# A change to a kernel

A Trainium2 kernel in raw Bass. Each change is traced through the code before it is run; then its result is given, and at the end why.

## The inputs

From the reference program:

~~~python
kernel_name = 'mk_recurrent_d2_jaxref_r8_8f3f67'
~~~

The reference program's inputs, by name, type and shape:

~~~text
L0_attn_w: float32 [4, 512, 128]
L0_attn_Wq: float32 [128, 128]
L0_attn_Wk: float32 [128, 128]
L0_attn_Wv: float32 [128, 128]
L0_attn_Wr: float32 [128, 128]
L0_attn_u_bias: float32 [16, 8]
L0_attn_v_bias: float32 [16, 8]
L0_ffn_w_gate: int32 [384, 128]
L0_ffn_w_up: int32 [384, 128]
L0_ffn_w_down: int32 [128, 384]
L1_attn_Wqkv: float32 [384, 128]
L1_attn_bqkv: float32 [384]
L1_attn_Wproj: float32 [128, 128]
L1_attn_bproj: float32 [128]
L1_ffn_Wr: float32 [128, 8]
L1_ffn_Wi: float32 [8, 128, 128]
L1_ffn_Wo: float32 [8, 128, 128]
~~~

## The kernel

This version passes the check below. Parts that the changes do not touch are left out, as marked.

~~~python
from contextlib import ExitStack
import numpy as np
import concourse.bass as bass
from concourse import mybir
from concourse.alu_op_type import AluOpType as ALU
ACT = mybir.ActivationFunctionType
AX = mybir.AxisListType
F32 = mybir.dt.float32
BF16 = mybir.dt.bfloat16
F16 = mybir.dt.float16
I32 = mybir.dt.int32
P = 128
NB, L, D = 4, 512, 128
H, DH = 16, 8
TPB = L // P
T = NB * TPB
HID = 384
E_CNT, TOPK = 8, 2
SCALE = 1.0 / float(np.sqrt(np.float32(DH)))
DEQ = 1.0 / 127.0
EPS = 1e-5
BIG = 1e30
G_TOP = 2.0 ** 14
P_TOP = 2.0 ** 12
SPLITS = 3
VW = SPLITS * (DH + 1)
ROWS = SPLITS * SPLITS * DH
T_LAG, LOW_LAG, V_LAG = 3, 4, 5
WIDE = L + P
WQ, WV, WK, WG, WU, WD, WI, WP, WQKV = 0, 1, 2, 3, 6, 9, 12, 20, 21
WBLOCKS = 24
QKVR = 3 * D + E_CNT
def tables():
    freq = (1.0 / 10000.0 ** (np.arange(0, D, 2, dtype=np.float64) / D)).astype(np.float32).astype(np.float64)
    f = np.repeat(freq, 2)[:, None]
    odd = (np.arange(D) % 2)[:, None]
    def waves(pos):
        return np.where(odd, np.cos(f * pos), np.sin(f * pos))
    key = np.arange(L, dtype=np.float64)[None, :]
    turn = f * (key - (L - 1))
    low = waves(key)
    up = waves(key - (2 * L - 1))
    cos_t = np.cos(turn)
    sin_t = np.where(odd, -np.sin(turn), np.sin(turn))
    rot = np.stack([np.concatenate([cos_t[:, c:c + L // 2], sin_t[:, c:c + L // 2]], 1) for c in (0, L // 2)], 1)
    mask = np.zeros((P, TPB, WIDE), np.float32)
    for tile in range(TPB):
        q = tile * P + np.arange(P)[:, None]
        k = np.arange(L)[None, :]
        bad = np.where(k < (tile + 1) * P, k > q, k < q + 2)
        mask[:, tile, :L][bad] = -BIG
        kd = tile * P + np.arange(P)[None, :]
        mask[:, tile, L:][kd < q + 2] = -BIG
    tri = np.tile((np.arange(E_CNT)[None, :] < np.arange(E_CNT)[:, None]).astype(np.float32).reshape(1, -1), (P, 1))
    last = np.zeros((P, T), np.float32)
    last[P - 1, TPB - 1::TPB] = BIG
    small = np.concatenate([np.eye(P, dtype=np.float32), tri, last], 1)
    def halves(a):
        hi = a.astype(np.float16)
        return np.stack([hi, (a - hi.astype(np.float64)).astype(np.float16)], 2)
    return {
# ... lines 62 to 66 left out
def build(nc, w, Wq, Wk, Wv, Wr, u_bias, v_bias, w_gate, w_up, w_down,
          Wqkv, bqkv, Wproj, bproj, Wr1, Wi, Wo, c_small, c_waves, c_rot, c_mask, out):
    ctx = ExitStack()
    with ctx:
        def sb(name, shape, dt=F32):
            return ctx.enter_context(nc.sbuf_tensor(name, shape, dt))
        def sem(name):
            return ctx.enter_context(nc.semaphore(name))
        qv_parts = nc.dram_tensor("qv_parts", (H, NB, SPLITS, DH, L), BF16, kind="Internal").ap()
        qu_parts = nc.dram_tensor("qu_parts", (H, NB, SPLITS, DH, L), BF16, kind="Internal").ap()
        k_parts = nc.dram_tensor("k_parts", (H, NB, 5, DH, L), BF16, kind="Internal").ap()
        wr_parts = nc.dram_tensor("wr_parts", (H, 5, DH, 2 * D), BF16, kind="Internal").ap()
# ... lines 79 to 91 left out
        small = sb("small", [P, P + E_CNT * E_CNT + T])
        ident = small[:, 0:P]
        tri = small[:, P:P + E_CNT * E_CNT]
        last_key = small[:, P + E_CNT * E_CNT:]
        waves = sb("waves", [P, 2, 2, L], F16)
        rot = sb("rot", [P, 2, L])
        mask = sb("mask", [P, TPB, WIDE])
        ub_col = sb("ub_col", [P, 1])
        vb_col = sb("vb_col", [P, 1])
        ub_row = sb("ub_row", [P, D])
        b_row = sb("b_row", [P, QKVR])
        bp_row = sb("bp_row", [P, D])
        arena = sb("arena", [P, 3 * NB * SPLITS * L // 2])
        parts = arena[:, :].bitcast(BF16).rearrange("p (a b s n) -> p a b s n", a=3, b=NB, s=SPLITS)
        qkv = arena[:, 0:T * QKVR].rearrange("p (t c) -> p t c", t=T)
        rest = sb("rest", [P, 2, L])
        v_parts = sb("v_parts", [P, T, H, VW], BF16)
        v_now = sb("v_now", [P, 2, D])
        norms = sb("norms", [P, 2])
        reach = sb("reach", [P, 1])
        sigma = sb("sigma", [P, 1])
        scale_in = sb("scale_in", [P, 1])
        scale_neg = sb("scale_neg", [P, 1])
        ones = sb("ones", [P, P])
        v_next = sb("v_next", [P, T, D])
        neg_s = sb("neg_s", [P, H, T])
        shift = sb("shift", [P, H, T])
        ffn = sb("ffn", [P, T, D])
        o_all = sb("o_all", [P, T, H, DH + 1])
        qu_st = sb("qu_st", [ROWS, 2, L], BF16)
        qv_st = sb("qv_st", [ROWS, 2, L], BF16)
        k_st = sb("k_st", [ROWS, 2, L], BF16)
        wr_st = sb("wr_st", [ROWS, 2 * D], BF16)
        work = sb("work", [P, 8708])
        def area(at, *shape):
            n = int(np.prod(shape))
            names = "abcd"[:len(shape)]
            return work[:, at:at + n].rearrange(f"p ({' '.join(names)}) -> p {' '.join(names)}",
                                                **dict(zip(names, shape)))
        turned_g = area(0, 2, L)
        g_sum = area(1024, 2, L // 2)
        s_sb = area(1536, 4, WIDE)
        prob = area(4096, 4, WIDE)
        probT = area(6656, 2, L).bitcast(F16).rearrange("p a (s n) -> p a s n", s=2)
        g_sb = area(7680, 2, 2 * L // 2 + 2).bitcast(F16).rearrange("p a (s n) -> p a s n", s=2)
        peak = sb("peak", [P, 2])
        pace = sb("pace", [P, 2])
        bank = [ctx.enter_context(nc.psum_tensor(f"bank{i}", [P, 2, 512], F32)) for i in range(4)]
        def B(i):
            return bank[i // 2][:, i % 2, :]
        in_x = [sem(f"in_x{i}") for i in range(2)]
        in_w0, in_wint, in_w1, in_small, in_tab, in_bias, in_b1 = (
            sem(n) for n in ("in_w0", "in_wint", "in_w1", "in_small", "in_tab", "in_bias", "in_b1"))
        block = ctx.enter_context(nc.Block())
        S = {}
        def s_(name):
            if name not in S:
                S[name] = sem(name)
            return S[name]
        names = ["cast", "g_sum", "norm_in", "norm", "reach_in", "reach", "sigma", "v_split", "hi_done", "dve_self", "sd", "xn_ready", "turned_a", "evac_v", "evac_a", "proj", "part1", "part_done",
                 "scr", "wr_done", "init", "tok", "vt", "qk", "neg", "gu", "th", "hT", "down", "th2", "ffn_ready",
                 "g_done", "g_rot", "g_ready", "scored", "maxed", "shifted", "exped", "merged", "turned", "evaced",
                 "pvd", "o_evac", "e1_in", "e1", "x2_ready", "sd2", "xn2", "turned_b", "evac_b", "qkvd", "qkvb",
                 "wcd", "wcb", "moed", "moes", "lmax", "lexp", "pmax", "pexp", "attn", "attnT", "attnTs", "pj",
                 "res", "gth", "fin", "stored"]
        for n in names:
            s_(n)
        ld = [sem(f"ld{i}") for i in range(2)]
        ldqv = [sem(f"ldqv{i}") for i in range(2)]
        ld_wr = sem("ld_wr")
        xr = w.rearrange("b (i p) c -> p (b i) c", p=P)
        outr = out.rearrange("b (i p) c -> p (b i) c", p=P)
        fills_a = [(0, "w", 0)] + [(i, "x", i - 1) for i in range(1, 5)] + [(i, "w", i - 4) for i in range(5, 10)]
        dve_fills = [f for f, _, _ in fills_a if f % 2 == 1]
        act_fills = [f for f, _, _ in fills_a if f % 2 == 0]
        def after_a(eng, f):
            if f % 2:
                eng.wait_ge(S["evac_v"], dve_fills.index(f) + 1)
            else:
                eng.wait_ge(S["evac_a"], act_fills.index(f) + 1)
        prod0 = area(0, T, D)
        tq = area(2048, 2, D)
        s_next = work[:, 2304:2560]
        th = area(2560, 3, L)
        hg = area(4096, 2, L)
        hTt = area(5120, 3, L)
        th2 = area(6656, 2, L)
        e1d = work[:, 0:H * T]
        e1 = work[:, 256:256 + H * T]
        num = area(512, 2, L)
        den = area(1536, 2, TPB * H)
        prod1 = area(2048, 2048)
        sc = area(4096, NB, NB, TPB * H)
        pr = area(5120, NB, NB, TPB * H)
        smax = area(6144, NB, TPB * H)
        ssum = area(6400, NB, TPB * H)
        gate = area(6656, T, E_CNT)
        rank = area(6784, T, E_CNT)
        rsum = area(6912, T)
        lg = area(6928, T, E_CNT)
        gt = area(2048, T, E_CNT * E_CNT)
        eq = area(3072, T, E_CNT * E_CNT)
        moe_tmp = area(2048, 2, E_CNT * D)
        attn = v_next
        attnT = ffn[:, :, :].rearrange("p t c -> p (t c)")
# ... lines 197 to 200 left out
        def _(sp):
# ... lines 202 to 215 left out
            def piece(scr, h, b, lo, hi):
                at = scr[h:h + 1, b] if isinstance(h, int) else scr[bass.ds(h, 1), b]
                return at[:, lo:hi].rearrange("a s d n -> (a s d) n")
            def load_qv(h, b, base):
                if base is not None:
                    sp.wait_ge(S["g_done"], base)
                for r in range(SPLITS):
                    rows = slice(r * SPLITS * DH, (r + 1) * SPLITS * DH)
                    sp.dma_start(qv_st[rows, b % 2, :], piece(qv_parts, h, b, 0, 3)).then_inc(ldqv[b % 2], 16)
            def load_quk(h, b, base):
                if base is not None:
                    sp.wait_ge(S["scored"], base)
                for r in range(SPLITS):
                    rows = slice(r * SPLITS * DH, (r + 1) * SPLITS * DH)
                    sp.dma_start(qu_st[rows, b % 2, :], piece(qu_parts, h, b, 0, 3)).then_inc(ld[b % 2], 16)
                    sp.dma_start(k_st[rows, b % 2, :], piece(k_parts, h, b, r, r + 3)).then_inc(ld[b % 2], 16)
            def load_wr(h, base):
                if base is not None:
                    sp.wait_ge(S["g_done"], base)
                at = wr_parts[h:h + 1] if isinstance(h, int) else wr_parts[bass.ds(h, 1)]
                for r in range(SPLITS):
                    rows = slice(r * SPLITS * DH, (r + 1) * SPLITS * DH)
                    sp.dma_start(wr_st[rows, :], at[:, r:r + 3].rearrange("a s d n -> (a s d) n")).then_inc(ld_wr, 16)
# ... lines 239 to 259 left out
        def _(pool):
# ... lines 261 to 279 left out
            for b in range(NB):
                for kind, (scr, n) in enumerate(((qv_parts, 3), (qu_parts, 3), (k_parts, 5))):
                    pool.wait_ge(S["part_done"], 2 + 3 * b + kind)
                    for s in range(n):
                        pool.dma_start(scr[:, b, s], parts[:, kind, b, s % 3, :]).then_inc(S["scr"], 16)
            def rotate(n, par, half, free):
                pool.wait_ge(S["g_rot"], n + 1)
                if free is not None:
                    pool.wait_ge(S["scored"], free)
                cols = slice(half * 256, half * 256 + 256)
                pool.tensor_tensor(g_sum[:, half, :], turned_g[:, half, 0:256], turned_g[:, half, 256:512],
                                   ALU.add).then_inc(S["g_sum"], 1)
                pool.tensor_tensor(g_sb[:, par, 0, cols], turned_g[:, half, 0:256], turned_g[:, half, 256:512],
                                   ALU.add).then_inc(S["g_sum"], 1)
                pool.wait_ge(S["g_sum"], 2 * n + 2)
                pool.tensor_tensor(g_sb[:, par, 1, cols], g_sum[:, half, :], g_sb[:, par, 0, cols],
                                   ALU.subtract).then_inc(S["g_ready"], 1)
            def merge(U, i):
                pool.wait_ge(S["exped"], U + 1)
                cols = slice(i * P, i * P + P)
                pool.tensor_tensor(prob[:, i, cols], prob[:, i, cols], prob[:, i, L:WIDE],
                                   ALU.add).then_inc(S["merged"], 1)
            def head(h, first, last):
                for b in range(NB):
                    for i in range(TPB):
                        if i in (1, 2) and not (last and b == NB - 1):
                            half = i - 1
                            n = h * 8 + 2 * (b + 1) + half
                            free = None if first and b == 0 else h * 16 + 4 * b
                            rotate(n, (b + 1) % 2, half, free)
                        merge(h * 16 + 4 * b + i, i)
            pool.wait_ge(S["ffn_ready"], NB)
            pool.memset(g_sb[:, :, :, L:], 0.0).then_inc(S["init"], 1)
            rotate(0, 0, 0, None)
            rotate(1, 0, 1, None)
            head(0, True, False)
            with pool.Fori(1, H - 1) as h:
                head(h, False, False)
            head(H - 1, False, True)
        @block.scalar
        def _(act):
# ... lines 321 to 325 left out
            for f, what, n in fills_a:
                if f % 2 == 0:
                    act.wait_ge(S["turned_a"], f + 1)
                    dst = wT[:, n * 512:(n + 1) * 512] if what == "w" else xnT[:, n * 512:(n + 1) * 512]
                    act.activation(dst, B(f % 8), ACT.Copy).then_inc(S["evac_a"], 1)
            act.wait_ge(in_w0, 64)
            act.wait_ge(S["cast"], 5)
            act.activation(wr_s[:, 0, :], wr_nat[:, :, :], ACT.Copy).then_inc(S["part1"], 1)
            act.wait_ge(S["sigma"], 1)
            for b in range(NB):
                for kind in range(3):
                    act.wait_ge(S["proj"], 2 * b + (1 if kind < 2 else 2))
                    src = B(2 * b + (kind == 2))
                    if kind < 2:
                        act.activation(parts[:, kind, b, 0, :], src, ACT.Identity,
                                       bias=(vb_col, ub_col)[kind][:, 0:1]).then_inc(S["part1"], 1)
                    else:
                        act.activation(parts[:, kind, b, 0, :], src, ACT.Copy).then_inc(S["part1"], 1)
            for t in range(T):
                act.wait_ge(S["tok"], t + 1)
                if t >= 2:
                    act.wait_ge(S["v_split"], t - 1)
                act.activation(v_now[:, t % 2, :], B(t % 8)[:, 128:256], ACT.Copy).then_inc(S["vt"], 1)
                act.activation(v_next[:, t, :], B(t % 8)[:, 256:384], ACT.Copy).then_inc(S["vt"], 1)
            for b in range(NB):
                for k in range(3):
                    j = 3 * b + k
                    act.wait_ge(S["gu"], j + 1)
                    if j >= 3:
                        act.wait_ge(S["hT"], j - 2)
                    act.activation(th[:, j % 3, :], B(2 * k), ACT.Tanh, scale=DEQ / 2).then_inc(S["th"], 1)
                act.wait_ge(S["down"], b + 1)
                if b >= 2:
                    act.wait_ge(S["ffn_ready"], b - 1)
                act.activation(th2[:, b % 2, :], B(6 + b % 2), ACT.Tanh, scale=DEQ ** 3 / 4).then_inc(S["th2"], 1)
            def evacuate(U, par, first):
                act.wait_ge(S["turned"], U + 1)
                if not first:
                    act.wait_ge(S["pvd"], U - 1)
                act.activation(probT[:, par, 0, :], B(4 + par), ACT.Copy, scale=P_TOP).then_inc(S["hi_done"], 1)
            def head(h, first):
                for b in range(NB):
                    for i in range(TPB):
                        u = 4 * b + i
                        U = h * 16 + u
                        act.wait_ge(S["shifted"], U + 1)
                        if not (first and u < 4):
                            act.wait_ge(S["turned"], U - 3)
                        bias = shift[:, h, u:u + 1] if isinstance(h, int) else shift[:, bass.ds(h, 1), u:u + 1]
                        act.activation(prob[:, i, :], s_sb[:, i, :], ACT.Exp, bias=bias,
                                       scale=scale_in[:, 0:1]).then_inc(S["exped"], 1)
                        if not (first and u < T_LAG):
                            evacuate(U - T_LAG, (u - T_LAG) % 2, first and u < T_LAG + 2)
            head(0, True)
            with act.Fori(1, H) as h:
                head(h, False)
            for back in range(T_LAG, 0, -1):
                evacuate(H * 16 - back, back % 2, False)
            act.wait_ge(S["e1_in"], 1)
            act.activation(e1, e1d, ACT.Exp).then_inc(S["e1"], 1)
            act.wait_ge(S["x2_ready"], T)
            act.activation(rstd[:, :], mean_var[:, :, 1], ACT.Sqrt, bias=eps_col[:, 0:1]).then_inc(S["sd2"], 1)
            for n in range(NB):
                act.wait_ge(S["turned_b"], n + 1)
                act.activation(xnT[:, n * L:(n + 1) * L], B(n), ACT.Copy).then_inc(S["evac_b"], 1)
            for n in range(2):
                act.wait_ge(S["wcd"], n + 1)
                act.activation(wc[:, 4 * n:4 * n + 4, :].rearrange("p e c -> p (e c)"), B(n), ACT.Copy).then_inc(S["wcb"], 1)
            act.wait_ge(S["lmax"], 1)
            act.activation(lg, lg, ACT.Exp).then_inc(S["lexp"], 1)
            act.wait_ge(S["pmax"], 1)
            act.activation(pr, sc, ACT.Exp, scale=SCALE).then_inc(S["pexp"], 1)
            for n in range(NB):
                act.wait_ge(S["attnT"], n + 1)
                act.activation(attnT[:, n * L:(n + 1) * L], B(n % 2), ACT.Copy).then_inc(S["attnTs"], 1)
            for n in range(NB):
                act.wait_ge(S["moes"], 4 * n + 4)
                act.activation(th_moe[:, n, :], moe[:, 4 * n:4 * n + 4, :].rearrange("p t c -> p (t c)"), ACT.Tanh,
                               scale=0.5).then_inc(S["gth"], 1)
        @block.vector
        def _(dve):
            c = [0]
            def link(ins):
                c[0] += 1
                ins.then_inc(S["qk"], 1)
                dve.wait_ge(S["qk"], c[0])
            dve.wait_ge(in_w0, 64)
            for k, src in enumerate((w_nat[:, WQ, :], wr_nat[:, 0, :])):
                dve.tensor_tensor_reduce(rest[:, k, 0:D], src, src, 1.0, 0.0, ALU.mult, ALU.add, norms[:, k:k + 1])\
                    .then_inc(S["norm_in"], 1)
            for half in range(2):
                dve.wait_ge(in_x[half], 16)
                for t in range(8 * half, 8 * half + 8):
                    dve.bn_stats(stats[:, t, :], x[:, t, :]).then_inc(S["dve_self"], 1)
            for t in range(T):
# ... lines 421 to 489 left out
                link(dve.tensor_copy(v2, vn))
                dve.tensor_tensor(v3, vn, v2, ALU.subtract).then_inc(S["v_split"], 1)
            dve.wait_ge(S["neg"], T)
            link(dve.tensor_reduce(s_next, prod0.rearrange("p t (h d) -> p (t h) d", d=DH), AX.X, ALU.add))
            dve.wait_ge(in_small, 16)
            link(dve.tensor_scalar(s_next, s_next, scale_neg[:, 0:1], None, ALU.mult))
            link(dve.tensor_tensor(neg_s[:, :, :].rearrange("p h t -> p t h"),
                                   s_next.rearrange("p (t h) -> p t h", h=H),
                                   last_key.unsqueeze(2).to_broadcast([P, T, H]), ALU.add))
            for b in range(NB):
                for k in range(3):
                    j = 3 * b + k
                    dve.wait_ge(S["th"], j + 1)
                    link(dve.scalar_tensor_tensor(out=hg[:, j % 2, :], in0=th[:, j % 3, :], scalar=1.0, in1=B(2 * k),
                                                  op0=ALU.add, op1=ALU.mult))
                    if b >= 1:
                        dve.wait_ge(S["down"], b)
                    dve.tensor_tensor(hTt[:, k, :], B(2 * k + 1), hg[:, j % 2, :], ALU.mult).then_inc(S["hT"], 1)
                dve.wait_ge(S["th2"], b + 1)
                dve.scalar_tensor_tensor(out=ffn[:, 4 * b:4 * b + 4, :].rearrange("p t c -> p (t c)"), in0=th2[:, b % 2, :],
                                         scalar=1.0, in1=B(6 + b % 2), op0=ALU.add, op1=ALU.mult).then_inc(S["ffn_ready"], 1)
            def rotate(n, half, first):
                dve.wait_ge(S["g_done"], n + 1)
                if not first:
                    dve.wait_ge(S["g_ready"], n - 1)
                dve.tensor_tensor(turned_g[:, half, :], B(6), rot[:, half, :], ALU.mult).then_inc(S["g_rot"], 1)
            def o_evacuate(h, b, n):
                dve.wait_ge(S["pvd"], 4 * n + 4)
                dst = o_all[:, 4 * b:4 * b + 4, h, :] if isinstance(h, int) else o_all[:, 4 * b:4 * b + 4, bass.ds(h, 1), :]
                src = B(7)[:, 0:4 * VW].rearrange("p (i s d) -> p i d s", i=4, s=SPLITS)
                if not isinstance(h, int):
                    dst = dst.rearrange("p i a d -> p i (a d)")
                dve.tensor_reduce(dst, src, AX.X, ALU.add).then_inc(S["o_evac"], 1)
            def low_half(U, par, first):
                dve.wait_ge(S["hi_done"], U + 1)
                dve.scalar_tensor_tensor(out=probT[:, par, 1, :], in0=B(4 + par), scalar=P_TOP, in1=probT[:, par, 0, :],
                                         op0=ALU.mult, op1=ALU.subtract).then_inc(S["evaced"], 1)
            def head(h, first, last):
                for b in range(NB):
                    for i in range(TPB):
                        u = 4 * b + i
                        U = h * 16 + u
                        par = u % 2
                        if i in (1, 2) and not (last and b == NB - 1):
                            rotate(h * 8 + 2 * (b + 1) + i - 1, i - 1, False)
                        if i == V_LAG - TPB and not (first and b < 2):
                            if b >= 2:
                                o_evacuate(h, b - 2, h * 4 + b - 2)
                            else:
                                o_evacuate(h - 1, b + 2, h * 4 + b - 2)
                        dve.wait_ge(S["scored"], U + 1)
                        if not (first and u < 4):
                            dve.wait_ge(S["exped"], U - 3)
                        dve.memset(pace[:, par:par + 1], 0.0)
                        dve.tensor_tensor_reduce(s_sb[:, i, :], bank[par][:, :, :].rearrange("p a c -> p (a c)")[:, 0:WIDE],
                                                 mask[:, i, :], 1.0, -3e38, ALU.add, ALU.max,
                                                 peak[:, par:par + 1]).then_inc(S["maxed"], 1)
                        if not (first and u < LOW_LAG):
                            low_half(U - LOW_LAG, (u - LOW_LAG) % 2, first)
                        dve.wait_ge(S["maxed"], U + 1)
                        if isinstance(h, int):
                            dst, oth = shift[:, h, u:u + 1], neg_s[:, h, u:u + 1]
                        else:
                            dst = shift[:, bass.ds(h, 1), u:u + 1].rearrange("p a c -> p (a c)")
                            oth = neg_s[:, bass.ds(h, 1), u:u + 1].rearrange("p a c -> p (a c)")
                        dve.scalar_tensor_tensor(out=dst, in0=peak[:, par:par + 1], scalar=scale_neg[:, 0:1], in1=oth,
                                                 op0=ALU.mult, op1=ALU.min).then_inc(S["shifted"], 1)
            dve.wait_ge(in_tab, 48)
            rotate(0, 0, True)
            rotate(1, 1, True)
            head(0, True, False)
            with dve.Fori(1, H - 1) as h:
                head(h, False, False)
            head(H - 1, False, True)
            o_evacuate(H - 1, NB - 2, H * 4 - 2)
            for back in range(LOW_LAG, 0, -1):
                low_half(H * 16 - back, back % 2, False)
            o_evacuate(H - 1, NB - 1, H * 4 - 1)
            link(dve.tensor_tensor(e1d, shift[:, :, :].rearrange("p h t -> p (h t)"),
                                   neg_s[:, :, :].rearrange("p h t -> p (h t)"), ALU.subtract))
            dve.sem_inc(S["e1_in"], 1)
            dve.wait_ge(S["e1"], 1)
            dve.wait_ge(S["o_evac"], NB * H)
            link(dve.tensor_scalar(e1, e1, P_TOP, None, ALU.mult))
            e1v = e1.rearrange("p (h t) -> p t h", h=H)
            for n in range(NB):
                ts = slice(4 * n, 4 * n + 4)
                nm = num[:, n % 2, :]
                nm4 = nm.rearrange("p (t h d) -> p t h d", t=4, h=H)
                dn = den[:, n % 2, :].rearrange("p (t h) -> p t h", h=H)
                link(dve.tensor_tensor(dn, o_all[:, ts, :, DH], e1v[:, ts, :], ALU.add))
                link(dve.reciprocal(dn, dn))
                for i in range(4):
                    t = 4 * n + i
                    row = nm4[:, i]
                    link(dve.tensor_tensor(row, v_next[:, t, :].rearrange("p (h d) -> p h d", d=DH),
                                           e1v[:, t, :].unsqueeze(2).to_broadcast([P, H, DH]), ALU.mult))
                    link(dve.tensor_tensor(row, o_all[:, t, :, 0:DH], row, ALU.add))
                    link(dve.tensor_tensor(row, row, dn[:, i, :].unsqueeze(2).to_broadcast([P, H, DH]), ALU.mult))
                link(dve.tensor_tensor(nm, nm, ffn[:, ts, :].rearrange("p t c -> p (t c)"), ALU.mult))
                xs = x[:, ts, :].rearrange("p t c -> p (t c)")
                link(dve.scalar_tensor_tensor(out=xs, in0=nm, scalar=DEQ ** 3 / 4, in1=xs, op0=ALU.mult, op1=ALU.add))
                for t in range(4 * n, 4 * n + 4):
                    link(dve.bn_stats(stats[:, t, :], x[:, t, :]))
                    dve.bn_aggr(mean_var[:, t, :], stats[:, t, :]).then_inc(S["x2_ready"], 1)
            dve.wait_ge(S["sd2"], 1)
            link(dve.reciprocal(rstd[:, :], rstd[:, :]))
            for t in range(T):
                dve.tensor_scalar(xn[:, t, :], x[:, t, :], mean_var[:, t, 0:1], rstd[:, t:t + 1],
                                  ALU.subtract, ALU.mult).then_inc(S["xn2"], 1)
# ... lines 600 to 624 left out
            for n in range(NB):
                qn = qkv[:, 4 * n:4 * n + 4, 0:D].unsqueeze(1).to_broadcast([P, NB, TPB, D])
                kn = qkv[:, :, D:2 * D].rearrange("p (m i) c -> p m i c", m=NB)
                link(dve.tensor_tensor(prod1.rearrange("p (m i c) -> p m i c", m=NB, i=TPB), qn, kn, ALU.mult))
                link(dve.tensor_reduce(sc[:, n, :, :].rearrange("p m x -> p (m x)"),
                                       prod1.rearrange("p (a d) -> p a d", d=DH), AX.X, ALU.add))
            link(dve.tensor_reduce(smax, sc.rearrange("p n m x -> p n x m"), AX.X, ALU.max))
            for n in range(NB):
                link(dve.tensor_tensor(sc[:, n], sc[:, n], smax[:, n, :].unsqueeze(1).to_broadcast([P, NB, TPB * H]), ALU.subtract))
            dve.sem_inc(S["pmax"], 1)
            dve.wait_ge(S["pexp"], 1)
            link(dve.tensor_reduce(ssum, pr.rearrange("p n m x -> p n x m"), AX.X, ALU.add))
            link(dve.reciprocal(ssum, ssum))
            for n in range(NB):
                link(dve.tensor_tensor(pr[:, n], pr[:, n], ssum[:, n, :].unsqueeze(1).to_broadcast([P, NB, TPB * H]), ALU.mult))
                vn = qkv[:, :, 2 * D:3 * D].rearrange("p t (h d) -> p t h d", d=DH)
                link(dve.tensor_tensor(prod1.rearrange("p (t h d) -> p t h d", t=T, h=H),
# ... lines 642 to 668 left out
        def _(pe):
# ... lines 670 to 673 left out
            for f, what, n in fills_a:
# ... lines 675 to 687 left out
                for j in range(4):
                    src = w_nat[:, 4 * n + j, :] if what == "w" else xn[:, 4 * n + j, :]
                    ins = pe.transpose(B(f % 8)[:, j * P:(j + 1) * P], src, ident)
                ins.then_inc(S["turned_a"], 1)
            for f in range(10):
                after_a(pe, f)
# ... lines 694 to 710 left out
            for b in range(NB):
# ... lines 712 to 718 left out
                if b >= 2:
                    pe.wait_ge(S["ffn_ready"], b - 1)
                for i in range(TPB):
                    for k in range(3):
                        ins = pe.matmul(B(6 + b % 2)[:, i * P:(i + 1) * P], hTt[:, k, i * P:(i + 1) * P],
                                        wT[:, (WD + k) * D:(WD + k + 1) * D], start=(k == 0), stop=(k == 2))
                ins.then_inc(S["down"], 1)
            def turn(n, par, half, first):
                if not first:
                    pe.wait_ge(S["g_rot"], n)
                cols = slice(half * 256, half * 256 + 256)
                pe.matmul(B(6)[:, 0:256], wr_st[:, 0:D], qv_st[:, par, cols], start=True, stop=True)
                pe.matmul(B(6)[:, 256:512], wr_st[:, D:2 * D], qv_st[:, par, cols], start=True, stop=True)\
                    .then_inc(S["g_done"], 1)
            def scores(U, par, spar, i, first):
                if not first:
                    pe.wait_ge(S["maxed"], U - 1)
                main, extra = bank[par][:, 0, :], bank[par][:, 1, 0:P]
                qu = qu_st[:, spar, i * P:(i + 1) * P]
                pe.matmul(main, qu, k_st[:, spar, :], start=True, stop=False)
                pe.matmul(extra, qu, k_st[:, spar, i * P:(i + 1) * P], start=True, stop=False)
                edge = (i + 1) * P
                for n, (pg, pw) in enumerate(((0, 0), (0, 1), (1, 0))):
                    g_low = g_sb[:, spar, pg, i * P:(i + 1) * P]
                    g_up = g_sb[:, spar, pg, i * P + 1:(i + 1) * P + 1]
                    done = n == 2
                    pe.matmul(main[:, 0:edge], g_low, waves[:, 0, pw, 0:edge], start=False, stop=(done and edge == L))
                    if edge < L:
                        pe.matmul(main[:, edge:L], g_up, waves[:, 1, pw, edge:L], start=False, stop=done)
                    ins = pe.matmul(extra, g_up, waves[:, 1, pw, i * P:edge], start=False, stop=done)
                ins.then_inc(S["scored"], 1)
            def transpose(U, par, i, first):
                pe.wait_ge(S["merged"], U + 1)
                if not first:
                    pe.wait_ge(S["evaced"], U - 1)
                for c in range(TPB):
                    ins = pe.transpose(B(4 + par)[:, c * P:(c + 1) * P], prob[:, i, c * P:(c + 1) * P], ident)
                ins.then_inc(S["turned"], 1)
            def values(U, h, u, n, first):
                b, i = u // 4, u % 4
                par = u % 2
                pe.wait_ge(S["evaced"], U + 1)
                if i == 0 and not first:
                    pe.wait_ge(S["o_evac"], n)
                for c in range(TPB):
                    if isinstance(h, int):
                        v = v_parts[:, 4 * b + c, h, :]
                    else:
                        v = v_parts[:, 4 * b + c, bass.ds(h, 1), :].rearrange("p a d -> p (a d)")
                    for half in range(2):
                        ins = pe.matmul(B(7)[:, i * VW:(i + 1) * VW], probT[:, par, half, c * P:(c + 1) * P], v,
                                        start=(c == 0 and half == 0), stop=(c == TPB - 1 and half == 1))
                ins.then_inc(S["pvd"], 1)
            def head(h, first, last):
                for b in range(NB):
                    for i in range(TPB):
                        u = 4 * b + i
                        U = h * 16 + u
                        if i in (0, 1) and not (last and b == NB - 1):
                            nb, nh = (b + 1, h) if b + 1 < NB else (0, h + 1)
                            if i == 0:
                                if nb == 0:
                                    pe.wait_ge(ld_wr, 48 * nh + 48)
                                pe.wait_ge(ldqv[nb % 2], 48 * (2 * nh + nb // 2 + 1))
                            turn(h * 8 + 2 * (b + 1) + i, nb % 2, i, False)
                        if i == 0:
                            pe.wait_ge(S["g_ready"], h * 8 + 2 * b + 2)
                            pe.wait_ge(ld[b % 2], 96 * (2 * h + b // 2 + 1))
                        scores(U, u % 2, b % 2, i, first and u < 2)
                        if not (first and u < T_LAG):
                            transpose(U - T_LAG, (u - T_LAG) % 2, (u - T_LAG) % 4, first and u < T_LAG + 2)
                        if u >= V_LAG:
                            values(U - V_LAG, h, u - V_LAG, h * 4 + (u - V_LAG) // 4, first and u < V_LAG + 4)
                        elif not first:
                            values(U - V_LAG, h - 1, 16 - V_LAG + u, h * 4 - 1, False)
            pe.wait_ge(S["ffn_ready"], NB)
            pe.wait_ge(in_tab, 48)
            pe.wait_ge(ld_wr, 48)
            pe.wait_ge(ldqv[0], 48)
            pe.wait_ge(S["init"], 8)
            turn(0, 0, 0, True)
            turn(1, 0, 1, False)
            head(0, True, False)
            with pe.Fori(1, H - 1) as h:
                head(h, False, False)
            head(H - 1, False, True)
            U = H * 16
            for k in range(V_LAG):
                if k < T_LAG:
                    transpose(U + k - T_LAG, (k - T_LAG) % 2, (k - T_LAG) % 4, False)
                u = 16 + k - V_LAG
                values(U + k - V_LAG, H - 1, u, (H - 1) * 4 + u // 4, False)
            for n in range(NB):
                pe.wait_ge(S["xn2"], 4 * n + 4)
                for i in range(4):
                    ins = pe.transpose(B(n)[:, i * P:(i + 1) * P], xn[:, 4 * n + i, :], ident)
                ins.then_inc(S["turned_b"], 1)
            for t in range(T):
                if t % 4 == 0:
                    pe.wait_ge(S["evac_b"], t // 4 + 1)
                if t >= 4:
                    pe.wait_ge(S["qkvb"], t - 3)
                else:
                    pe.wait_ge(S["evaced"], H * 16)
                    pe.wait_ge(S["o_evac"], H * NB)
                pe.matmul(B(4 + t % 4)[:, 0:QKVR], xnT[:, t * P:(t + 1) * P], wT[:, WQKV * D:], start=True, stop=True)\
                    .then_inc(S["qkvd"], 1)
            pe.wait_ge(in_w1, 80)
            for n in range(2):
                for j in range(4):
                    e = 4 * n + j
                    ins = pe.matmul(B(n)[:, j * D:(j + 1) * D], wT[:, (WI + e) * D:(WI + e + 1) * D], wo1[:, e, :],
                                    start=True, stop=True)
                ins.then_inc(S["wcd"], 1)
            pe.wait_ge(S["wcb"], 2)
            for n in range(NB):
                pe.wait_ge(S["attn"], n + 1)
                if n >= 2:
                    pe.wait_ge(S["attnTs"], n - 1)
                for i in range(4):
                    ins = pe.transpose(B(n % 2)[:, i * P:(i + 1) * P], attn[:, 4 * n + i, :], ident)
                ins.then_inc(S["attnT"], 1)
            for n in range(NB):
                pe.wait_ge(S["attnTs"], NB)
                for i in range(4):
                    t = 4 * n + i
                    ins = pe.matmul(B((2, 3, 0, 1)[n])[:, i * D:(i + 1) * D], attnT[:, t * P:(t + 1) * P],
                                    wT[:, WP * D:(WP + 1) * D], start=True, stop=True)
                ins.then_inc(S["pj"], 1)
            pe.wait_ge(S["qkvb"], T)
            for t in range(T):
                if t >= 2:
                    pe.wait_ge(S["moes"], t - 1)
                for a in range(2):
                    ins = pe.matmul(bank[2 + t % 2][:, a, :], xnT[:, t * P:(t + 1) * P],
                                    wc[:, 4 * a:4 * a + 4, :].rearrange("p e c -> p (e c)"), start=True, stop=True)
                ins.then_inc(S["moed"], 1)
_INS = ["L0_attn_w", "L0_attn_Wq", "L0_attn_Wk", "L0_attn_Wv", "L0_attn_Wr", "L0_attn_u_bias", "L0_attn_v_bias",
        "L0_ffn_w_gate", "L0_ffn_w_up", "L0_ffn_w_down", "L1_attn_Wqkv", "L1_attn_bqkv", "L1_attn_Wproj",
        "L1_attn_bproj", "L1_ffn_Wr", "L1_ffn_Wi", "L1_ffn_Wo"]
def kernel(**inputs):
# ... lines 860 to 862 left out
    from concourse.bass_utils import run_bass_kernel_spmd as _run
    nc = _bacc.Bacc("TRN2", target_bir_lowering=False, num_devices=1)
    arrays, args = {}, []
    for name, a in [(n, inputs[n]) for n in _INS] + list(tables().items()):
        a = _np.ascontiguousarray(a)
        arrays[f"in_{name}"] = a
        args.append(nc.dram_tensor(f"in_{name}", a.shape, _mybir.dt.from_np(a.dtype), kind="ExternalInput").ap())
    out = nc.dram_tensor("out", (NB, L, D), _mybir.dt.float32, kind="ExternalOutput").ap()
# ... lines 871 to 874 left out
~~~

## The check

Each version is built for the chip and then run in the instruction-level simulator with its race detector on. The run must end, and the outputs must be finite and agree with the reference within bounds. A version can fail by a data race, a semaphore race, a deadlock, NaN or inf, wrong values, a read of memory that it has not written, or a refusal by the build. The simulator fills memory that was never written with NaN and refuses most reads of bytes that still belong to an earlier tile. The race detector takes semaphore waits and drains, with what follows from them, as order. Queue order serves between TensorE's matmuls and transposes, except in the row-tile case below; on another engine it does not order a compute instruction's write after an earlier compute instruction's read, whatever the distance. It also counts as data races, when nothing orders them, two engines on one PSUM bank and 32-partition quadrant, reads included; two matmuls from different row tiles of one tiling mode into one bank and quadrant; and two Pool instructions in which different Q7 cores both read or both write the same 16 partitions, the cores being counted from each operand's start partition. A wait on an engine's compute instruction covers its earlier compute instructions. Most reads of SBUF or PSUM bytes last written under another tensor's name are refused, padding included.

## Change 1, to the kernel above

~~~diff
--- before.py
+++ after.py
@@ -25,7 +25,7 @@
 SPLITS = 3
 VW = SPLITS * (DH + 1)
 ROWS = SPLITS * SPLITS * DH
-T_LAG, LOW_LAG, V_LAG = 3, 4, 5
+T_LAG, HI_LAG, LOW_LAG, V_LAG = 4, 5, 6, 7
 WIDE = L + P
 WQ, WV, WK, WG, WU, WD, WI, WP, WQKV = 0, 1, 2, 3, 6, 9, 12, 20, 21
 WBLOCKS = 24
@@ -122,7 +122,7 @@
         qv_st = sb("qv_st", [ROWS, 2, L], BF16)
         k_st = sb("k_st", [ROWS, 2, L], BF16)
         wr_st = sb("wr_st", [ROWS, 2 * D], BF16)
-        work = sb("work", [P, 8708])
+        work = sb("work", [P, 9732])
         def area(at, *shape):
             n = int(np.prod(shape))
             names = "abcd"[:len(shape)]
@@ -132,8 +132,8 @@
         g_sum = area(1024, 2, L // 2)
         s_sb = area(1536, 4, WIDE)
         prob = area(4096, 4, WIDE)
-        probT = area(6656, 2, L).bitcast(F16).rearrange("p a (s n) -> p a s n", s=2)
-        g_sb = area(7680, 2, 2 * L // 2 + 2).bitcast(F16).rearrange("p a (s n) -> p a s n", s=2)
+        probT = area(6656, 4, L).bitcast(F16).rearrange("p a (s n) -> p a s n", s=2)
+        g_sb = area(8704, 2, 2 * L // 2 + 2).bitcast(F16).rearrange("p a (s n) -> p a s n", s=2)
         peak = sb("peak", [P, 2])
         pace = sb("pace", [P, 2])
         bank = [ctx.enter_context(nc.psum_tensor(f"bank{i}", [P, 2, 512], F32)) for i in range(4)]
@@ -358,29 +358,29 @@
                 if b >= 2:
                     act.wait_ge(S["ffn_ready"], b - 1)
                 act.activation(th2[:, b % 2, :], B(6 + b % 2), ACT.Tanh, scale=DEQ ** 3 / 4).then_inc(S["th2"], 1)
-            def evacuate(U, par, first):
+            def high_half(U, u, first):
                 act.wait_ge(S["turned"], U + 1)
                 if not first:
-                    act.wait_ge(S["pvd"], U - 1)
-                act.activation(probT[:, par, 0, :], B(4 + par), ACT.Copy, scale=P_TOP).then_inc(S["hi_done"], 1)
+                    act.wait_ge(S["pvd"], U - 3)
+                act.activation(probT[:, u % 4, 0, :], B(4 + u % 2), ACT.Copy, scale=P_TOP).then_inc(S["hi_done"], 1)
             def head(h, first):
                 for b in range(NB):
                     for i in range(TPB):
                         u = 4 * b + i
                         U = h * 16 + u
+                        if not (first and u < HI_LAG):
+                            high_half(U - HI_LAG, (u - HI_LAG) % 4, first and u < HI_LAG + 4)
                         act.wait_ge(S["shifted"], U + 1)
                         if not (first and u < 4):
                             act.wait_ge(S["turned"], U - 3)
                         bias = shift[:, h, u:u + 1] if isinstance(h, int) else shift[:, bass.ds(h, 1), u:u + 1]
                         act.activation(prob[:, i, :], s_sb[:, i, :], ACT.Exp, bias=bias,
                                        scale=scale_in[:, 0:1]).then_inc(S["exped"], 1)
-                        if not (first and u < T_LAG):
-                            evacuate(U - T_LAG, (u - T_LAG) % 2, first and u < T_LAG + 2)
             head(0, True)
             with act.Fori(1, H) as h:
                 head(h, False)
-            for back in range(T_LAG, 0, -1):
-                evacuate(H * 16 - back, back % 2, False)
+            for back in range(HI_LAG, 0, -1):
+                high_half(H * 16 - back, -back % 4, False)
             act.wait_ge(S["e1_in"], 1)
             act.activation(e1, e1d, ACT.Exp).then_inc(S["e1"], 1)
             act.wait_ge(S["x2_ready"], T)
@@ -520,9 +520,9 @@
                 if not isinstance(h, int):
                     dst = dst.rearrange("p i a d -> p i (a d)")
                 dve.tensor_reduce(dst, src, AX.X, ALU.add).then_inc(S["o_evac"], 1)
-            def low_half(U, par, first):
+            def low_half(U, u):
                 dve.wait_ge(S["hi_done"], U + 1)
-                dve.scalar_tensor_tensor(out=probT[:, par, 1, :], in0=B(4 + par), scalar=P_TOP, in1=probT[:, par, 0, :],
+                dve.scalar_tensor_tensor(out=probT[:, u % 4, 1, :], in0=B(4 + u % 2), scalar=P_TOP, in1=probT[:, u % 4, 0, :],
                                          op0=ALU.mult, op1=ALU.subtract).then_inc(S["evaced"], 1)
             def head(h, first, last):
                 for b in range(NB):
@@ -545,7 +545,7 @@
                                                  mask[:, i, :], 1.0, -3e38, ALU.add, ALU.max,
                                                  peak[:, par:par + 1]).then_inc(S["maxed"], 1)
                         if not (first and u < LOW_LAG):
-                            low_half(U - LOW_LAG, (u - LOW_LAG) % 2, first)
+                            low_half(U - LOW_LAG, (u - LOW_LAG) % 4)
                         dve.wait_ge(S["maxed"], U + 1)
                         if isinstance(h, int):
                             dst, oth = shift[:, h, u:u + 1], neg_s[:, h, u:u + 1]
@@ -561,9 +561,10 @@
             with dve.Fori(1, H - 1) as h:
                 head(h, False, False)
             head(H - 1, False, True)
-            o_evacuate(H - 1, NB - 2, H * 4 - 2)
             for back in range(LOW_LAG, 0, -1):
-                low_half(H * 16 - back, back % 2, False)
+                low_half(H * 16 - back, -back % 4)
+                if back == TPB + 1:
+                    o_evacuate(H - 1, NB - 2, H * 4 - 2)
             o_evacuate(H - 1, NB - 1, H * 4 - 1)
             link(dve.tensor_tensor(e1d, shift[:, :, :].rearrange("p h t -> p (h t)"),
                                    neg_s[:, :, :].rearrange("p h t -> p (h t)"), ALU.subtract))
@@ -756,7 +757,6 @@
                 ins.then_inc(S["turned"], 1)
             def values(U, h, u, n, first):
                 b, i = u // 4, u % 4
-                par = u % 2
                 pe.wait_ge(S["evaced"], U + 1)
                 if i == 0 and not first:
                     pe.wait_ge(S["o_evac"], n)
@@ -766,7 +766,7 @@
                     else:
                         v = v_parts[:, 4 * b + c, bass.ds(h, 1), :].rearrange("p a d -> p (a d)")
                     for half in range(2):
-                        ins = pe.matmul(B(7)[:, i * VW:(i + 1) * VW], probT[:, par, half, c * P:(c + 1) * P], v,
+                        ins = pe.matmul(B(7)[:, i * VW:(i + 1) * VW], probT[:, i, half, c * P:(c + 1) * P], v,
                                         start=(c == 0 and half == 0), stop=(c == TPB - 1 and half == 1))
                 ins.then_inc(S["pvd"], 1)
             def head(h, first, last):
@@ -804,10 +804,10 @@
             head(H - 1, False, True)
             U = H * 16
             for k in range(V_LAG):
+                u = 16 + k - V_LAG
+                values(U + k - V_LAG, H - 1, u, (H - 1) * 4 + u // 4, False)
                 if k < T_LAG:
                     transpose(U + k - T_LAG, (k - T_LAG) % 2, (k - T_LAG) % 4, False)
-                u = 16 + k - V_LAG
-                values(U + k - V_LAG, H - 1, u, (H - 1) * 4 + u // 4, False)
             for n in range(NB):
                 pe.wait_ge(S["xn2"], 4 * n + 4)
                 for i in range(4):
~~~

### Trace

1. Hunks in order.
   - The constants become T_LAG 4, HI_LAG 5, LOW_LAG 6, V_LAG 7.
   - `work` grows from 8708 to 9732 words.
   - `probT` goes from 2 to 4 slots at 6656, and `g_sb` moves from 7680 to 8704.
   - ACT: `evacuate` becomes `high_half`, slot u%4, bank B(4+u%2), waiting on `pvd` U-3. It is now issued before the Exp, and its tail runs 5 tiles.
   - DVE: `low_half` uses slot u%4. The tail now places `o_evacuate` of batch 62 after back == 5.
   - PE: `values` reads `probT[:, i]`, and in the tail values precede transpose.

2. Layout. `probT` takes 4*512 = 2048 words, 6656 to 8704. Its bitcast gives 1024 F16 per slot, split s=2, n=512. `g_sb` takes 2*514 = 1028 words, 8704 to 9732, which is exactly the end. Each part is 514 F16, so g_up at column 385..513 stays inside. The memset of `L:` follows the view, so columns 512 and 513 are written under `work`.

3. Does SBUF still hold it? Growth is 4096 bytes per partition. The printed tensors sum to about 151 KB per partition, but lines 79 to 91 (x, xn, xnT, wT and others) are left out, so no total can be formed. This stays a residual risk.

4. Do the new slots overlap live early data? `th2` at 6656..7680 shares slots 0 and 1. `high_half(0)` waits on `turned`, PE's transpose waits on `merged`, and Pool first waited on `ffn_ready` NB, which follows DVE's last `th2` read. Slots 2 and 3 (7680..8704) meet no printed early area. Later `gate`, `rank`, `rsum` and `lg` lie in slot 0. They come after `o_evacuate` of batch 63, which waits on `pvd` 256, so all probT reads are over.

5. Slot reuse in `probT`. Tile V's high half overwrites tile V-4's. ACT waits on `pvd` >= V-3, which counts tiles 0..V-4. Values of V-4 waited on `evaced` V-3, so DVE's read of the high half is also over. The wait is skipped for `first and u < 9`, which is tiles 0..3. Tile 4 waits on pvd 1. The low half of V waits on `hi_done` V+1, which carries ACT's pvd wait.

6. Banks B(4), B(5). Transpose V waits on `evaced` V-1, so tile V-2's low half is done, and that one waited on tile V-2's `hi_done`. ACT's read for V+2 needs `turned`, itself after `evaced` of V. When DVE reads V, ACT can at most read V+1, in the other bank. The first two transposes skip the wait, but PE has waited on `ffn_ready` NB by then. There is no PSUM collision of the kind the Trainium skill's "PSUM — Partial Sum Buffer" describes by bank and quadrant.

7. Index agreement. PE in head: transpose(U-4) uses i=(u-4)%4, matching where Exp put that tile. Values in the elif branch use 9+u for u=0..6, and (9+u)%4 equals (U-7)%4. Only u=3 gives i=0 (tile 12, batch 3), with n = h*4-1, correct. Direct branch at u=15: tile 8, n = h*4+2, correct. The `first and u < 11` skip covers batch 0 only. The tail `-back % 4` gives 3,0,1,2,3 for backs 5..1, that is tiles 251..255: 251%4=3, correct; DVE's back 6 gives 2 for tile 250, correct.

8. Middle trip, step U, for a cycle. PE: scores(U) needs maxed of U-2; transpose(U-4) needs evaced of U-6; values(U-7) needs evaced of U-7. DVE: scored U, exped of U-4, the reduce, then low_half(U-6) needs hi_done of U-6, which ACT issues at step U-1 before Exp(U-1). ACT: high_half(U-5) needs turned of U-5 (PE step U-1) and pvd of U-9 (PE step U-2). Exp(U) needs turned of U-4, PE step U, which hangs on DVE's low_half(U-6) and not on Exp(U). No loop.

9. `o_evacuate` now sits at i=3. For U=16h+4b+3 it waits for tile U-8, values at PE step U-1, which needs evaced of U-8 from DVE step U-2. PE's values(U-7) at step U waits for this evacuation. PE step U scores come first and do not need it. Batch b=0 of head 1 evacuates batch 2 of head 0, n = 2. Correct.

10. `rotate` and `turn`. turn at i=0,1 and rotate at i=1,2 still precede the step's scored wait. DVE's step i=0 needs only hi_done of U-6, available. Pool's rotate at i=1 follows merge(4b), whose Exp needs turned of 4b-4 at PE step 4b. Closed.

11. Moving `high_half` before Exp removes an implied order: formerly hi_done told DVE that Exp of the same step, thus `shifted`, was over. Does DVE's `peak[:, par]` write at U still follow the read by the shift of U-2? At step U-1, `dve.wait_ge(S["maxed"], U+1)` waits for tile U-1's reduce, issued after that shift read; a wait on a compute instruction covers earlier compute instructions of the engine. That also covers the `pace` memset.

12. `s_sb[i]` rewrite waits on exped of U-4, and `prob[i]` rewrite on turned of U-4, which waited on merged. `g_sum` reuse goes through g_rot, which DVE issued after g_ready. None of these leaned on the moved instruction.

13. Tail. PE's last head step did transpose(251) and values(248); DVE did low(249), ACT high(250).
   - DVE low(250), low(251); PE k=0 values(249), transpose(252) on low(250).
   - k=1 values(250), transpose(253) on low(251).
   - k=2 values(251) gives pvd 252, and DVE's o_evacuate(62) proceeds; then low(252) lets transpose(254) go.
   - k=3 values(252) needs o_evac 63 and evaced 253, both there; transpose(255) needs low(253).
   - k=4..6 follow low(253..255), and o_evacuate(63) sees pvd 256. It completes, with 64 evacuations.

14. After the loop, `e1d` reads `shift`. Is the last shift write seen? ACT's high(251) is after Exp(255), which waited on shifted 256, and DVE waited on that hi_done. `e1d` over `turned_g` follows scored 256, which needed every g_ready. `den` and `prod1` over `s_sb` come after the `e1` wait, past all Exps.

15. Weighing. Every changed wait holds in first, middle and last trips, and the values computed are unchanged. The riskiest access is ACT's high write into a slot of four, closed by `act.wait_ge(S["pvd"], U - 3)`. What remains open is SBUF space behind omitted lines. The forecast is a pass.

Verdict before the run: it passes the check (chance of passing: 87 in 100).

### Result

The version passed the check.

## Why change 1 passed

A near version deadlocked:

~~~text
DeadlockException: Deadlock detected!
simulate(): machine quiescent with 36 timeline(s) still parked — deadlock:
  core 0 I-1132: parked on SemWait { wait: SyncWait { sync_type: semaphore, id: 148, ant_name: Some("turned"), wait_mode: sem_ge_imm, wait_value: Some(255), wait_reg: None }, receive_overhead_ns: 4 }
  core 0 I-2314: parked on SemWait { wait: SyncWait { sync_type: semaphore, id: 150, ant_name: Some("pvd"), wait_mode: sem_ge_imm, wait_value: Some(252), wait_reg: None }, receive_overhead_ns: 7 }
[cut]
~~~

From that version to this one:

~~~diff
--- before.py
+++ after.py
@@ -805,8 +805,8 @@
             U = H * 16
             for k in range(V_LAG):
+                u = 16 + k - V_LAG
+                values(U + k - V_LAG, H - 1, u, (H - 1) * 4 + u // 4, False)
                 if k < T_LAG:
                     transpose(U + k - T_LAG, (k - T_LAG) % 2, (k - T_LAG) % 4, False)
-                u = 16 + k - V_LAG
-                values(U + k - V_LAG, H - 1, u, (H - 1) * 4 + u // 4, False)
             for n in range(NB):
                 pe.wait_ge(S["xn2"], 4 * n + 4)
~~~

The risky place is the tail, where no further `scores` run and PE, ACT and DVE only drain each other. On PE, `values(U + k - V_LAG, ...)` now stands before `transpose(U + k - T_LAG, ...)`.

At k = 2, `values` handles tile 251 and brings `pvd` to 252. DVE needs exactly that: after `low_half` of tile 251 (`if back == TPB + 1`) it runs `o_evacuate` with n = 62, which waits for 4*62 + 4 = 252. Only then does it reach `low_half` of tile 252, raising `evaced` to 253, the value that `transpose` of tile 254 waits for.

The near version has the two PE calls in the other order. `transpose(254)` waits for `evaced` 253, DVE waits for `pvd` 252 before it can give it, and `values(251)` stands behind the transpose. The message shows the `pvd` 252 wait. Its `turned` 255 wait is likely ACT's `high_half` of tile 254, starved by that transpose. PE's own parked wait is in the cut part.

The rule comes from the code: each engine takes its waits in program order, so an increment behind a wait cannot satisfy it. In the steady loop, `high_half` before Exp and four `probT` slots leave no such loop.

On a chip. No chip run of this version is shown, and a pass in the simulator leaves that open.

The trace in hindsight. The forecast was right. Step 13 decided it: it ran the tail with real tiles and found `pvd` 252 from `values(251)` before `transpose(254)`, the order that the near version lacks. Its numbers recount correctly.

Step 10 is false in "DVE's step i=0 needs only hi_done of U-6": that step also waits for `scored` U+1, `exped` U-3 and its own `maxed` U+1. Step 8 had the first two, so nothing changes.

Step 15 named the `probT` slot reuse as riskiest. That wait is sound, but the near version broke at the tail order.

Step 3 left SBUF space open because of left-out lines; the pass settles that for the build.

To carry over. When the lags of a software pipeline across engines change, run the drain after the loop by hand for each engine: for every wait, check that the increment it needs does not stand behind another wait of the same cycle.
